# A change to a kernel

A Trainium2 kernel in raw Bass. Each change is traced through the code before it is run; then its result is given, and at the end why.

## The inputs

From the reference program:

~~~python
kernel_name = 'mk_seq_postln_d1_jaxref_r4_0ffbc5'
_drawn_inputs = setup_inputs
def setup_inputs(seed: int=0):
    np.random.seed(seed)
    _w = jnp.asarray
    def _L0_attn_setup():
        import math
        import jax, jax.numpy as jnp
        import numpy as np
        NUM_HEAD = 16
        EMB = 512
        HEAD_DIM = EMB // NUM_HEAD
        B, T = (2, 512)
        def get_slopes(n):
            start = 2 ** (-2 ** (-(math.log2(n) - 3)))
            return np.array([start * start ** i for i in range(n)], dtype=np.float32)
        key = jax.random.key(seed)
        ks = jax.random.split(key, 5)
        x = jax.random.normal(ks[0], (B, T, EMB), jnp.float32)
        def w(k, scale=0.02):
            return jax.random.normal(k, (EMB, EMB), jnp.float32) * scale
        return {'x': x, 'Wq': w(ks[1]), 'bq': jnp.zeros((EMB,), jnp.float32), 'Wk': w(ks[2]), 'bk': jnp.zeros((EMB,), jnp.float32), 'Wv': w(ks[3]), 'bv': jnp.zeros((EMB,), jnp.float32), 'Wo': w(ks[4], scale=0.02 / math.sqrt(24)), 'bo': jnp.zeros((EMB,), jnp.float32)}
    _L0_attn_in = _L0_attn_setup()
    def _L0_ffn_setup():
        import jax, jax.numpy as jnp
        import numpy as np
        D_MODEL = 512
        D_FF = 2048
        N_EXPERTS = 4
        B, S = (2, 512)
        key = jax.random.key(seed)
        ks = jax.random.split(key, 6)
        scale = 0.02
        return {'hidden_states': jax.random.normal(ks[0], (B, S, D_MODEL), dtype=jnp.float32), 'Wr': jax.random.normal(ks[1], (D_MODEL, N_EXPERTS), dtype=jnp.float32) * scale, 'br': jnp.zeros((N_EXPERTS,), dtype=jnp.float32), 'Wg': jax.random.normal(ks[2], (N_EXPERTS, D_MODEL, D_FF), dtype=jnp.float32) * scale, 'Wu': jax.random.normal(ks[3], (N_EXPERTS, D_MODEL, D_FF), dtype=jnp.float32) * scale, 'Wd': jax.random.normal(ks[4], (N_EXPERTS, D_FF, D_MODEL), dtype=jnp.float32) * scale}
    _L0_ffn_in = _L0_ffn_setup()
    _d = {'L0_attn_x': _L0_attn_in['x'], 'L0_attn_Wq': _L0_attn_in['Wq'], 'L0_attn_bq': _L0_attn_in['bq'], 'L0_attn_Wk': _L0_attn_in['Wk'], 'L0_attn_bk': _L0_attn_in['bk'], 'L0_attn_Wv': _L0_attn_in['Wv'], 'L0_attn_bv': _L0_attn_in['bv'], 'L0_attn_Wo': _L0_attn_in['Wo'], 'L0_attn_bo': _L0_attn_in['bo'], 'L0_ffn_Wr': _L0_ffn_in['Wr'], 'L0_ffn_br': _L0_ffn_in['br'], 'L0_ffn_Wg': _L0_ffn_in['Wg'], 'L0_ffn_Wu': _L0_ffn_in['Wu'], 'L0_ffn_Wd': _L0_ffn_in['Wd']}
    _x0 = _d['L0_attn_x']
    _d['L0_attn_x'] = jax.random.normal(jax.random.fold_in(jax.random.key(seed), 1), (4, 512, 512), dtype=_x0.dtype)
    del _x0
    return _d
def setup_inputs(seed=0):
    import zlib
    import numpy as np
    out = dict(_drawn_inputs(seed))
    spreads = {'L0_attn_bq': (0.0, 0.8),
     'L0_attn_bk': (0.0, 0.8),
     'L0_attn_bv': (0.0, 0.8),
     'L0_attn_bo': (0.0, 0.1),
     'L0_ffn_br': (0.0, 0.394)}
    factors = {'L0_attn_Wq': 8.0, 'L0_attn_Wk': 8.0, 'L0_attn_Wv': 4.601, 'L0_attn_Wo': 3.733}
    for name, (base, spread) in spreads.items():
        noise = np.random.default_rng([zlib.crc32(name.encode()), seed]).standard_normal(out[name].shape)
        drawn = base * np.exp(spread * noise) if base else spread * noise
        out[name] = jnp.asarray(drawn.astype(out[name].dtype))
    for name, factor in factors.items():
        out[name] = (out[name] * factor).astype(out[name].dtype)
    return out
~~~

## The kernel

This version passes the check below. Parts that the changes do not touch are left out, as marked.

~~~python
import math
from collections import deque
from contextlib import ExitStack
import numpy as np
import concourse.bass as bass
from concourse import mybir
F32 = mybir.dt.float32
F32R = mybir.dt.float32r
I32 = mybir.dt.int32
U32 = mybir.dt.uint32
ALU = mybir.AluOpType
ACT = mybir.ActivationFunctionType
AX_X = mybir.AxisListType.X
P = 128
NB, SEQ, D = 4, 512, 512
# ... lines 16 to 18 left out
KT = D // P
# ... lines 20 to 24 left out
NS = NT + NE - 1
# ... lines 26 to 36 left out
WK, WQ, WV, WO = range(4)
LOW, HIGH = {WQ: 0, WK: 3}, {WQ: 1, WK: 2}
LOW_PARTS = tuple(LOW.values())
STACKED = ((HIGH[WQ], HIGH[WK]), (LOW[WQ], HIGH[WK]), (HIGH[WQ], LOW[WK]))
FIRST = {WK: P, WQ: P, WV: 2 * P, WO: D}
# ... lines 42 to 62 left out
SPLIT_BY = {0: "K", 1: "Q", 3: "V", 9: "bv_wo"}
EQ, DIFF, EXPD, MAX, POS, TILES, TMP, W, FULL, PAST = range(10)
# ... lines 65 to 68 left out
def columns(n, part):
# ... lines 70 to 87 left out
def cost_of(job):
    kind, t = job[0], job[1]
    return {"xT": [53] * 4, "K": [213] * 12, "Q": [213] * 12, "V": [107] * 24, "bv_wo": [213] * 12,
            "OT": [53] * (3 if t // QT == LAST else 4), "OP": [213] * (9 if t // QT == LAST else 12),
            "x1t": [53] * 4, "logit": [107] * 8, "OT_last": [53] * 4, "OP_rest": [213] * 3}[kind]
class Plan:
    def __init__(self):
        self.number, self.bank, self.before, self.act_number = {}, {}, {}, {}
# ... lines 96 to 101 left out
    def add(self, job, banks, bank=None):
        n = len(self.number)
        self.number[job] = n + 1
        if bank is None:
            bank = n % banks
        self.bank[job] = bank
        self.before[job] = self.used.get(bank)
        self.used[bank] = job
        if job[0] not in ("bv_wo", "OP", "OP_rest", "logit"):
# ... lines 111 to 117 left out
def make_plan():
    plan = Plan()
    first = [("xT", 0, k) for k in range(KT)] + [("K", 0), ("Q", 0), ("V", 0, 0), ("V", 0, 1)]
    for n, job in enumerate(first):
        plan.add(job, 2, n if job[0] == "xT" else None)
        plan.flushed[job] = 0
# ... lines 124 to 126 left out
    def needs(job):
        kind, t = job[0], job[1]
        if kind == "xT":
            return [("x", t, job[2])]
        if kind in ("K", "Q", "V"):
            group = t * 2 if kind == "V" else t
            return [("read", "xT", group // GPB, k) for k in range(KT)] + [("split", kind)]
# ... lines 134 to 140 left out
        for job in pending:
# ... lines 142 to 148 left out
    def work(u, half, share):
# ... lines 150 to 152 left out
        while (left if last_half else budget > 0 and (left or queue)):
            if not left:
                order = sorted(queue, key=lambda j: rank(u, half, j))
                now_job = next((j for j in order if all(k in ready for k in needs(j))), None)
                if now_job is None:
                    return
                prior = plan.used.get(len(plan.number) % 2)
                if prior is not None and plan.flushed.get(prior, STEPS) + (1 - half) > u:
# ... lines 161 to 175 left out
    def rank(u, half, job):
        g = min(u // PER_GROUP, NG - 1)
        if job[0] in ("K", "Q"):
            later_rows = g % GPB == 2 and 0 < g // GPB < LAST
            return 3 if later_rows and kq_owed(g, u) / (2 * max(KQ_DUE - u % PER_GROUP, 1) - half) < 0.8 * SHARE[g // GPB][g % GPB] else 1
        if job[0] == "V" and g % GPB:
            return (3, 1, 3)[g % GPB - 1]
        return {"xT": 0, "OT": 0, "x1t": 1, "logit": 1 if g // GPB == LAST else 4}.get(job[0], 2)
    def kq_owed(g, u):
        later_kq = 2 * 12 * 213 if u - g * PER_GROUP < KQ_STEP and 0 < g < NG - 1 else 0
        now = sum(c for _, c in left) if left and now_job[0] in ("K", "Q") else 0
        return later_kq + now + sum(sum(cost_of(j)) for j in queue if j[0] in ("K", "Q"))
# ... lines 188 to 193 left out
    for u in range(STEPS):
# ... lines 195 to 207 left out
        if u < WORK:
# ... lines 209 to 211 left out
            if step == 0:
                if g == 0:
                    queue.extend([("K", 1), ("Q", 1), ("bv_wo", 0)])
                elif m == 0:
                    queue.appendleft(("V", g // 2, 1))
                elif m == 1 and b or g == 2:
                    queue.appendleft(("V", b * GPB // 2 + 1, 1))
# ... lines 219 to 221 left out
                if m == GPB - 1 and b + 1 < NB:
                    next_x = b + 1
                    queue.append(("V", (g + 1) // 2, 0))
            for j in range(QT):
                if next_x and ("x", next_x, j) in ready and ("xT", next_x, j) not in turned:
                    turned.append(("xT", next_x, j))
                    queue.appendleft(turned[-1])
            if m == 0 and g and step == VL:
                queue.append(("V", g // 2 + 1, 0))
            if step == KQ_STEP and 0 < g < NG - 1:
                if g == 1:
                    queue.extend([("K", 2), ("Q", 2), ("V", 1, 0)])
                else:
                    first = [j for j in queue if j[0] == "xT" or m == 0 and j[0] == "V"]
                    for j in first:
                        queue.remove(j)
                    queue.extendleft(reversed(first + [("K", g + 1), ("Q", g + 1)]))
# ... lines 239 to 254 left out
    plan.after_loop = []
    for bank in range(2, 6):
        plan.used.pop(bank, None)
    for job in list(queue):
        plan.add(job, 6)
        plan.after_loop.append(job)
    plan.tail = [("OT_last", 0)] + [("OP_rest", t) for t in range(T0, NT)] + [
        ("x1t", T0), ("x1t", T0 + 1), ("logit", T0), ("x1t", T0 + 2), ("logit", T0 + 1),
        ("x1t", T0 + 3), ("logit", T0 + 2), ("logit", T0 + 3)]
    for job in plan.tail:
        plan.add(job, 6)
    return plan
def build(nc, x, Wq, bq, Wk, bk, Wv, bv, Wo, bo, Wr, br, Wg, Wu, Wd,
          c_ident, c_dist, c_before, c_small, c_qscale, out):
    SLOPE = slopes()
    plan = make_plan()
# ... lines 271 to 273 left out
    with ExitStack() as ctx:
        ctx.enter_context(nc.allow_non_contiguous_dma(reason="small vectors laid across partitions"))
        def semaphore(name):
            return ctx.enter_context(nc.semaphore(name))
        banks = [ctx.enter_context(nc.psum_tensor(f"bank{i}", [P, 512], F32)) for i in range(8)]
        side_banks = banks[6:8] + banks[0:4]
# ... lines 280 to 320 left out
        w_hi = [p1.put(f"w_hi{n}", [P, KT, D], F32R) for n in range(3)]
        w_lo = [p1.put(f"w_lo{n}", [P, KT, D], F32R) for n in range(3)]
        after_kqv = p1.at
        w_hi.append(p1.put("w_hi3", [P, KT, D], F32R))
# ... lines 325 to 331 left out
        xT_hi = p1.put("xT_hi", [P, KT, SEQ], F32R)
# ... lines 333 to 358 left out
        before = early.put("before", [P, P], F32)
# ... lines 360 to 392 left out
        s_whi, s_wlo, s_wlo1 = semaphore("w_hi_done"), semaphore("w_lo_done"), semaphore("w_lo_by_pool")
# ... lines 394 to 407 left out
        s_side, s_side_act, s_side_dve = semaphore("side_done"), semaphore("side_hi_taken"), semaphore("side_taken")
# ... lines 409 to 432 left out
        def done(*job):
            return plan.number[job]
        W_ORDER = [(WK, 0), (WQ, 0), (WV, 0), (WK, 1), (WQ, 1), (WV, 1)]
        w_count = {w: n + 1 for n, w in enumerate(W_ORDER)}
        xT_count = {b: max(done("xT", b, k) for k in range(KT)) for b in range(NB)}
        kqv_done = max(done("K", NG - 1), done("Q", NG - 1), done("V", NG // 2 - 1, 1))
# ... lines 439 to 461 left out
        number, found = banks[2][:, 0:NS], route[:, POS, :, :].rearrange("p t e -> p (t e)")[:, 0:NS]
        def stack_rows(h, q_part, k_part):
            return qk[h * HD:(h + 1) * HD, q_part:k_part + 1:k_part - q_part, :].bitcast(F32)
        def sync(sp):
            def load_weight(n, part):
                cols = columns(n, part)
                w = {WK: Wk, WQ: Wq, WV: Wv, WO: Wo}[n]
# ... lines 469 to 472 left out
            def load_first_part(h, n, low):
                rows = slice(h * HD, (h + 1) * HD)
                for r, (q_part, k_part) in enumerate(STACKED):
                    part = k_part if n == WK else q_part
                    if (part in LOW_PARTS) == low:
                        sp.dma_start(stack[r * HD:(r + 1) * HD, h, 1 if n == WK else 0, :].bitcast(F32),
                                     qk[rows, part, :].bitcast(F32)).then_inc(s_stack[h], 16)
            def load_first_stack(h, n, job):
                sp.wait_ge(s_side_act, plan.act_number[job])
                load_first_part(h, n, False)
                sp.wait_ge(s_side_dve, plan.number[job])
                load_first_part(h, n, True)
            def load_stacks(hd):
                g, h = divmod(hd, GH)
                sp.wait_ge(s_side_dve, max(done("K", g), done("Q", g)))
# ... lines 488 to 524 left out
            load_weight(WK, 1)
            load_weight(WQ, 1)
            sp.dma_start(dist[:, :], c_dist).then_inc(s_const2, 16)
            sp.dma_start(before[:, :], c_before).then_inc(s_const2, 16)
# ... lines 529 to 532 left out
            for h in (0, 1):
                load_first_stack(h, WK, ("K", 0))
            for h in (0, 1):
                load_first_stack(h, WQ, ("Q", 0))
# ... lines 537 to 540 left out
            for u in range(STEPS):
                if is_head_step(u, ROW_AT):
                    load_row((u - ROW_AT) // PER_HEAD)
                for _ in range(2):
                    if (next_stack < NB * NH and plan.flushed[("Q", next_stack // GH)] <= u
# ... lines 546 to 548 left out
                for t in [job[1] for job in plan.taken_at[u] if job[0] == "OP" and job[1] < T0]:
                    sp.wait_ge(s_side_dve, done("OP", t))
# ... lines 551 to 575 left out
        def tensor(pe):
# ... lines 577 to 582 left out
            def side(job, i0, i1):
                kind, t = job[0], job[1]
                bank = side_banks[plan.bank[job]]
                prior = plan.before[job]
                if i0 == 0 and prior is not None:
                    pe.wait_ge(s_side_dve, plan.number[prior])
                if i0 == 0 and prior is None and plan.number[job] > KT:
# ... lines 590 to 594 left out
                if kind == "xT":
# ... lines 596 to 602 left out
                elif kind in ("K", "Q"):
                    n, m = {"K": WK, "Q": WQ}[kind], t % GPB
                    cols = slice(m * P, (m + 1) * P)
                    if i0 == 0:
                        pe.wait_ge(s_whi, w_count[n, part_of(n, m)])
# ... lines 608 to 611 left out
                        pe.wait_ge(s_side_dve, xT_count[t // GPB])
                    mm = products(bank[:, :], lambda k: w_hi[n][:, k, cols], lambda k: w_lo[n][:, k, cols],
                                  lambda k: xT_hi[:, k, :], lambda k: xT_lo[:, k, :], range(KT), i0, i1)
                elif kind == "V":
                    half = job[2]
                    heads = slice(t * 2 * P % D, t * 2 * P % D + 2 * P)
                    if i0 == 0:
                        if heads.stop <= FIRST[WV]:
                            pe.wait_ge(s_whi, w_count[WV, 0])
                            pe.wait_ge(s_wlo, WV + 1)
                        else:
                            pe.wait_ge(s_whi, w_count[WV, 1])
                            pe.wait_ge(s_wlo1, WV + 1)
                        pe.wait_ge(s_side_dve, xT_count[t * 2 // GPB])
                    for n in range(2):
                        j = slice((2 * half + n) * P, (2 * half + n + 1) * P)
                        a, b = max(i0 - 12 * n, 0), min(i1 - 12 * n, 12)
                        if a < b:
                            mm = products(bank[:, n * 2 * P:(n + 1) * 2 * P],
                                          lambda k: xT_hi[:, k, j], lambda k: xT_lo[:, k, j],
                                          lambda k: w_hi[WV][:, k, heads], lambda k: w_lo[WV][:, k, heads], range(KT), a, b)
                elif kind == "bv_wo":
# ... lines 634 to 636 left out
                    mm = products(bank[:, :], lambda k: oT_hi[:, k, :], lambda k: oT_lo[:, k, :],
                                  lambda k: w_hi[WO][:, k, :], lambda k: w_lo[WO][:, k, :], range(KT), i0, i1)
# ... lines 639 to 643 left out
                        mm = pe.transpose(bank[:, k * P:(k + 1) * P], o_tok[:, b % 2, i, k * P:(k + 1) * P], ident[:, :])
                elif kind == "OT_last":
                    pe.wait_ge(s_o, NB * NH)
                    for i in range(QT):
                        mm = pe.transpose(bank[:, i * P:(i + 1) * P], o_tok[:, LAST % 2, i, (KT - 1) * P:], ident[:, :])
                elif kind == "OP":
                    if i0 == 0:
                        pe.wait_ge(s_side_dve, done("OT", t))
                        pe.wait_ge(s_wo, 1)
                    mm = products(bank[:, :], lambda k: oT_hi[:, k, :], lambda k: oT_lo[:, k, :],
                                  lambda k: w_hi[WO][:, k, :], lambda k: w_lo[WO][:, k, :],
                                  range(KT if t < T0 else KT - 1), i0, i1)
                elif kind == "OP_rest":
                    pe.wait_ge(s_side_dve, done("OT_last", 0))
                    mm = products(bank[:, :], lambda k: oT_hi[:, t % QT, :], lambda k: oT_lo[:, t % QT, :],
                                  lambda k: w_hi[WO][:, k, :], lambda k: w_lo[WO][:, k, :], [KT - 1], i0, i1)
                elif kind == "x1t":
                    if i0 == 0:
                        pe.wait_ge(s_ln, t + 1)
                    for k in range(i0, i1):
                        mm = pe.transpose(bank[:, k * P:(k + 1) * P], x1_row(t)[:, k * P:(k + 1) * P], ident[:, :])
                else:
                    w2 = wr_split[:, :, :, :].rearrange("p k s e -> p k (s e)")
                    if i0 == 0:
                        pe.wait_ge(s_side_dve, done("x1t", t))
                        pe.wait_ge(s_wr, 1)
                    for q in range(i0, i1):
                        k, st = q // 2, (x1T_hi, x1T_lo)[q % 2][x1T_at(t)]
                        mm = pe.matmul(bank[:, 0:2 * NE], st[:, k, :], w2[:, k, :], start=(q == 0), stop=(q == 2 * KT - 1))
                if i1 == len(cost_of(job)):
                    mm.then_inc(s_side, 1)
            def unit_scores(u):
                hd, n = divmod(u, PER_HEAD)
                slot, bank = hd % NSTK, banks[u % 2]
                if n == 0:
                    pe.wait_ge(s_stack[slot], stack_count(hd))
                if u >= 2:
                    pe.wait_ge(s_biased, u - 1)
                for i, at, width in spans(QUERY_TILES[n]):
                    mm = pe.matmul(bank[:, at:at + width], q_stack[0:3 * HD, slot, i * P:(i + 1) * P],
                                   k_stack[0:3 * HD, slot, 0:width], start=True, stop=True)
                mm.then_inc(s_scores, 1)
            def unit_turned(u):
                hd, n = divmod(u, PER_HEAD)
                slot, bank = hd % NSTK, banks[2 + u % 2]
                if n == 0:
                    pe.wait_ge(s_rowin[hd % 2], 16 * (hd // 2 + 1))
                if u == 0:
                    pe.wait_ge(s_onesrow, 1)
                if u >= 2:
                    pe.wait_ge(s_exp, u - 1)
                for j, at, width in key_spans(KEY_TILES[n]):
                    mm = pe.matmul(bank[:, at:at + width], k_stack[:, slot, j * P:(j + 1) * P], q_stack[:, slot, j * P:SEQ],
                                   start=True, stop=True)
                mm.then_inc(s_sT, 1)
            def row_of_maxima(hd):
                pe.wait_ge(s_biased, (hd + 1) * PER_HEAD)
                pe.transpose(banks[2 + (hd + 1) % 2][0:QT, 2 * P:3 * P], neg_max[:, hd % NMAX, :], ident[:, :]).then_inc(s_maxT, 1)
            def unit_values(u):
                hd, n = divmod(u, PER_HEAD)
                g, h = divmod(hd, GH)
                bank = banks[4 + hd % 2]
                pe.wait_ge(s_pTlo, u + 1)
                if u % (2 * PER_GROUP) == 0:
                    pe.wait_ge(s_side_dve, max(done("V", g // 2, 0), done("V", g // 2, 1)))
                if u == 0:
                    pe.wait_ge(s_vones, 2 * QT)
                if n == 0 and hd >= 2:
                    pe.wait_ge(s_pvsum, hd - 1)
                opens, closes = KEY_TILES[0][0], KEY_TILES[-1][-1]
                for j, at, _ in key_spans(KEY_TILES[n]):
                    for part in (pT_hi, pT_lo):
                        for c0, c1 in ((0, opens * P), (opens * P, SEQ)) if j == 0 and part is pT_hi else ((j * P, SEQ),):
                            mm = pe.matmul(bank[0:VW, c0:c1], v[:, g // 2 % 2, j, g % 2 * GH + h, :],
                                           part[:, u % NP, at + c0 - j * P:at + c1 - j * P],
                                           start=(j == opens and part is pT_hi), stop=(j == closes and part is pT_lo))
                mm.then_inc(s_pv, 1)
            def head_values(hd):
                bank = banks[4 + hd % 2]
                pe.wait_ge(s_pvT, hd + 1)
# ... lines 724 to 731 stand in the diff
                if LAG <= u < U + LAG:
                    unit_turned(u - LAG)
                if is_head_step(u, ROW_AT):
                    row_of_maxima((u - ROW_AT) // PER_HEAD)
                if u < WORK:
                    for job, i0, i1 in plan.slices[u, 0]:
                        side(job, i0, i1)
                if u >= VL:
                    unit_values(u - VL)
                if u < WORK:
                    for job, i0, i1 in plan.slices[u, 1]:
                        side(job, i0, i1)
                if is_head_step(u, VL + PER_HEAD):
                    head_values((u - VL - PER_HEAD) // PER_HEAD)
            head_values(NB * NH - 1)
            def stay_awake(n):
                for _ in range(n):
                    pe.matmul(banks[4][:, :], up_w[0][0][:, 0, 0:P], up_w[0][0][:, 0:2, :].rearrange("p a f -> p (a f)"),
                              start=True, stop=True)
            pe.wait_ge(s_uphi, 2 * KT)
            pe.wait_ge(s_pvsum, NB * NH - 1)
            for job in plan.after_loop + plan.tail:
                side(job, 0, len(cost_of(job)))
                stay_awake({("OT", NT - 1): 6, ("OT_last", 0): 5, ("OP_rest", NT - 1): 7, ("x1t", T0 + 1): 9}.get(job, 0))
            pe.wait_ge(s_route, R_HOT)
            pe.wait_ge(s_counting, 1)
            hot = hot_pad[:, NT - 1:, :].rearrange("p t e -> p (t e)")
            pe.matmul(banks[1][:, 0:NT * NE], ones_r[:, :], hot, start=True, stop=True).then_inc(s_counts, 1)
            pe.matmul(banks[0][:, 0:NT * NE], before_r[:, :], hot, start=True, stop=True).then_inc(s_rank, 1)
            stay_awake(18)
            pe.wait_ge(s_placed, 2)
            for t in range(NT):
                if t % NB == 0:
                    pe.wait_ge(s_route, R_LANE + t // NB + 1)
                mm = pe.matmul(banks[2][:, 0:3 * SW], lane_hot[:, t, :], placed[:, t, :, :].rearrange("p k s -> p (k s)"),
                               start=(t == 0), stop=(t == NT - 1))
            mm.then_inc(s_listed, 1)
            stay_awake(28)
            registers = {}
            def split_rows(s):
                bank = banks[4 + s % 3]
                pe.wait_ge(s_rows[s], 16)
                if s >= 3:
                    pe.wait_ge(s_xsTlo, s - 2)
                for k in range(KT):
                    mm = pe.transpose(bank[:, k * P:(k + 1) * P], y[:, s, k * P:(k + 1) * P], ident[:, :])
                mm.then_inc(s_xsT, 1)
            def up_pair(c, pr):
                idx = c * NPAIR + pr
                bank = banks[U_BANKS[idx % 3]]
                if c == 0:
                    for s in (PAIRS[pr] if pr == 0 else ()) + (PAIRS[pr + 1] if pr + 1 < NPAIR else ()):
                        split_rows(s)
                if idx >= 3:
                    pe.wait_ge(s_h, idx - 2)
                if pr == 0:
                    pe.wait_ge(s_uphi, (c + 1) * NE * KT)
                    pe.wait_ge(s_uplo, up_pool_count(c, NE - 1))
                    if c:
                        pe.wait_ge(s_uplo_dve, c)
                for n, s in enumerate(PAIRS[pr]):
                    if c == 0:
                        pe.wait_ge(s_xsTlo, s + 1)
                        if s == 0:
                            pe.wait_ge(s_route, R_SLOT)
                        registers[s] = pe.alloc_register(f"slot{s}_expert")
                        pe.load(registers[s], slot_expert[0:1, s:s + 1])
                    at = pe.snap(registers[s], min_val=0, max_val=(NE - 1) * 2 * P) * 1
                    seq = [(a, w, k) for k in range(KT) for a, w in ((xsT_hi, 0), (xsT_lo, 0), (xsT_hi, 1))]
                    for q, (a, w, k) in enumerate(seq):
                        mm = pe.matmul(bank[:, n * 2 * P:(n + 1) * 2 * P], a[:, s, k, :],
                                       up_w[w][k][:, :, :].rearrange("p a f -> p (a f)")[:, bass.ds(at, 2 * P)],
                                       start=(q == 0), stop=(q == len(seq) - 1))
                mm.then_inc(s_up, 1)
            def transpose_pair(c, pr):
                idx = c * NPAIR + pr
                bank = banks[T_BANKS[idx % 2]]
                pe.wait_ge(s_h, idx + 1)
                if idx >= 2:
                    pe.wait_ge(s_hTlo, idx - 1)
# ... lines 812 to 848 left out
        def scalar(act):
            def split_weight(n, part):
                cols = columns(n, part)
# ... lines 852 to 855 left out
                act.activation(w_hi[n][:, :, cols], w_raw[:, n, :, cols], ACT.Copy).then_inc(s_whi, 1)
            def take(job):
# ... lines 858 to 860 left out
                bank = side_banks[plan.bank[job]]
                act.wait_ge(s_side, plan.number[job])
                if kind == "xT":
                    if t:
                        act.wait_ge(s_side, max(done("K", t * GPB - 1), done("Q", t * GPB - 1), done("V", t * GPB // 2 - 1, 1)))
                    hi = act.activation(xT_hi[:, :, job[2] * P:(job[2] + 1) * P],
                                        bank[:, :].rearrange("p (k n) -> p k n", k=KT), ACT.Copy)
                elif kind in ("K", "Q"):
                    n, m = {"K": WK, "Q": WQ}[kind], t % GPB
# ... lines 870 to 876 left out
                elif kind == "V":
# ... lines 878 to 917 left out
            def unit_split(u):
                n = sum(width for _, _, width in key_spans(KEY_TILES[u % PER_HEAD]))
# ... lines 920 to 942 left out
            for n, W_ in ((WK, Wk), (WQ, Wq)):
                act.dma_start(w_raw[:, n, :, columns(n, 0)],
                              W_.rearrange("(k p) n -> p k n", p=P)[:, :, columns(n, 0)]).then_inc(s_w[n, 0], 16)
            act.dma_start(qscale[:, :], c_qscale).then_inc(s_qscale, 16)
            act.dma_start(w_raw[:, WV, :, columns(WV, 0)],
                          Wv.rearrange("(k p) n -> p k n", p=P)[:, :, columns(WV, 0)]).then_inc(s_w[WV, 0], 16)
            split_weight(WK, 0)
            for k in range(KT):
                take(("xT", 0, k))
            split_weight(WQ, 0)
            take(("K", 0))
            split_weight(WV, 0)
            take(("Q", 0))
            split_weight(WK, 1)
            split_weight(WQ, 1)
            act.wait_ge(s_side_dve, done("Q", 0))
# ... lines 959 to 962 left out
            take(("V", 0, 0))
            take(("V", 0, 1))
# ... lines 965 to 981 left out
            def row_squares(n):
                act.wait_ge(s_side_dve, done("OP_rest", T0 + n))
# ... lines 984 to 1079 left out
        def vector(dve):
            def split_weight(n):
                cols = columns(n, 0)
                dve.wait_ge(s_whi, w_count[n, 0])
                dve.tensor_tensor(w_lo[n][:, :, cols], w_raw[:, n, :, cols], w_hi[n][:, :, cols].bitcast(F32),
                                  ALU.subtract).then_inc(s_wlo, 1)
            def take(job):
                kind, t = job[0], job[1]
                bank = side_banks[plan.bank[job]]
                if job in plan.act_number:
                    dve.wait_ge(s_side_act, plan.act_number[job])
                else:
                    dve.wait_ge(s_side, plan.number[job])
                if kind == "xT":
                    rows = slice(job[2] * P, (job[2] + 1) * P)
                    lo = dve.tensor_tensor(xT_lo[:, :, rows], bank[:, :].rearrange("p (k n) -> p k n", k=KT),
                                           xT_hi[:, :, rows].bitcast(F32), ALU.subtract)
                elif kind in ("K", "Q"):
                    n, m = {"K": WK, "Q": WQ}[kind], t % GPB
                    lo = dve.scalar_tensor_tensor(qk[:, LOW[n], :], bank[:, :], bias_col[:, n, m:m + 1],
                                                  qk[:, HIGH[n], :].bitcast(F32), ALU.add, ALU.subtract)
                elif kind == "V":
# ... lines 1102 to 1112 left out
                elif kind in ("OP", "OP_rest"):
                    dve.wait_ge(s_xbo, t + 1)
                    if kind == "OP_rest":
                        dve.wait_ge(s_side_dve, done("OP", t))
# ... lines 1117 to 1131 left out
                lo.then_inc(s_side_dve, 1)
            def moments(t):
                dve.wait_ge(s_side_dve, done("OP", t))
# ... lines 1135 to 1154 left out
            def unit_masked(u):
# ... lines 1156 to 1161 left out
                starts = [at // P for _, at, _ in key_spans(KEY_TILES[n])]
# ... lines 1163 to 1174 left out
            split_weight(WK)
            for k in range(KT):
                take(("xT", 0, k))
            split_weight(WQ)
            take(("K", 0))
            split_weight(WV)
            take(("Q", 0))
            take(("V", 0, 0))
            take(("V", 0, 1))
# ... lines 1184 to 1216 left out
            dve.wait_ge(s_side_dve, done("logit", NT - 1))
# ... lines 1218 to 1264 left out
            step(dve.tensor_scalar(row_token[:, :], number, -1.0, 0.0, ALU.add, ALU.max))
# ... lines 1266 to 1275 left out
            step(dve.tensor_scalar(found, number, 0.0, float(TRASH), ALU.is_equal, ALU.mult))
            step(dve.scalar_tensor_tensor(out_token[:, :], number, -1.0, found, ALU.add, ALU.add))
# ... lines 1278 to 1367 left out
        def gpsimd(pool):
# ... lines 1369 to 1378 left out
            def scale_q(part):
                cols = columns(WQ, part)
# ... lines 1381 to 1384 left out
            def split_weight(n):
                cols = columns(n, 1)
                pool.wait_ge(s_whi, w_count[n, 1])
                pool.tensor_tensor(w_lo[n][:, :, cols], w_raw[:, n, :, cols], w_hi[n][:, :, cols].bitcast(F32),
# ... lines 1389 to 1400 left out
            split_weight(WK)
# ... lines 1402 to 1405 left out
            pool.tensor_tensor(causal[:, :], before[:, :], ident[:, :], ALU.add).then_inc(s_summed, 1)
# ... lines 1407 to 1410 left out
            pool.tensor_copy(w_hi[WO][:, :, :], w_raw[:, WO, :, :]).then_inc(s_wo_hi, 1)
            pool.wait_ge(s_wo_hi, 1)
            pool.tensor_tensor(w_lo[WO][:, :, :], w_raw[:, WO, :, :], w_hi[WO][:, :, :].bitcast(F32),
# ... lines 1414 to 1420 left out
            pool.tensor_copy(before_r[:, :], before[:, :])
# ... lines 1422 to 1428 left out
            def add_bias_to_x(b, j):
                if j == 0:
                    pool.wait_ge(s_side_dve, max(done("bv_wo", 0), xT_count[b]))
# ... lines 1432 to 1455 left out
            def unit_low(u):
                n = sum(width for _, _, width in key_spans(KEY_TILES[u % PER_HEAD]))
# ... lines 1458 to 1592 left out
~~~

## The check

Each version is built for the chip and then run in the instruction-level simulator with its race detector on. The run must end, and the outputs must be finite and agree with the reference within bounds. A version can fail by a data race, a semaphore race, a deadlock, NaN or inf, wrong values, a read of memory that it has not written, or a refusal by the build. The simulator fills memory that was never written with NaN and refuses most reads of bytes that still belong to an earlier tile.

## Change 1, to the kernel above

~~~diff
--- before.py
+++ after.py
@@ -724,8 +724,16 @@
                 for i in range(QT):
                     mm = pe.transpose(bank[:, i * VW:(i + 1) * VW], pvT[:, i * P:(i + 1) * P], ident[0:VW, 0:VW])
                 mm.then_inc(s_back, 1)
+            def wake(n, columns):
+                for _ in range(n):
+                    pe.matmul(side_banks[plan.bank["V", 0, 1]][:, :], w_hi[WK][:, 0, 0:P], columns, start=True, stop=True)
             for job in list(plan.number)[0:KT + 4]:
                 side(job, 0, len(cost_of(job)))
+                if job == ("xT", 0, KT - 1):
+                    pe.wait_ge(s_whi, w_count[WK, 0])
+                    wake(3, w_hi[WK][:, :, 0:P])
+                if job == ("K", 0):
+                    wake(10, xT_hi[:, 0, :])
             for u in range(STEPS):
                 if u < U:
                     unit_scores(u)
~~~

### Trace

1. Hunk by hunk.
   - A new helper `wake(n, columns)` issues `n` matmuls into `side_banks[plan.bank["V", 0, 1]][:, :]`. The stationary operand is `w_hi[WK][:, 0, 0:P]`. No increment is attached.
   - In the loop over the first `KT + 4` jobs, after `("xT", 0, KT - 1)`, there is a wait on `s_whi` for `w_count[WK, 0]`, then `wake(3, w_hi[WK][:, :, 0:P])`.
   - After `("K", 0)`, there is `wake(10, xT_hi[:, 0, :])`.

2. Which bank is it? `first` is four xT jobs, then K, Q, V half 0 and V half 1. `plan.add(job, 2, n if job[0] == "xT" else None)` gives the xT jobs plan banks 0, 1, 2, 3. For the rest `bank = n % banks` with n = 4, 5, 6, 7 gives K 0, Q 1, V half 0 bank 0 and V half 1 bank 1. So `plan.bank["V", 0, 1]` is 1. `side_banks = banks[6:8] + banks[0:4]` makes it `banks[7]`. Earlier users of `banks[7]` are `("xT", 0, 1)`, number 2, then `("Q", 0)`, number 6, then V half 1, number 8.

3. Operands of the stationary side and the first moving side. `w_hi[WK]` columns 0 to P are written by ACT in `act.activation(w_hi[n][:, :, cols], ..., ACT.Copy).then_inc(s_whi, 1)`. `FIRST[WK]` is P, and `W_ORDER` puts `(WK, 0)` first, so `w_count[WK, 0]` is 1. The body of `columns` is left out, but part 0 serving the first key group fits 0:P. The added wait for 1 covers the bytes read. Both operands are SBUF F32R, as in the K products, and the output is 512 fp32 columns, one bank.

4. Shape of the first moving operand: `w_hi[WK][:, :, 0:P]` is [128, 4, 128], and the output is [128, 512]. The element counts agree at 512. Whether the builder insists on equal ranks is not in the printed lines; the Trainium skill does not say. This leaves some chance of a refusal but is not a finding.

5. Can the first wake stall for ever? ACT runs `split_weight(WK, 0)` before its first `take`, and that split feeds from a weight DMA, not from PE. PE is past all four transposes. The wait is met, so no deadlock arises here.

6. Does anything still read `banks[7]` when the first three wake matmuls write it? PE transposes x into it as job 2 and increments `s_side`. ACT reads it in `take(("xT", 0, 1))`: after `act.wait_ge(s_side, plan.number[job])`, the activation reads `bank[:, :]` into `xT_hi`. DVE reads it again in `tensor_tensor(xT_lo..., bank[:, :]..., xT_hi..., ALU.subtract)`, which then raises `s_side_dve` to 2.
   PE order is: transposes into banks 6, 7, 0, 1; wait `s_whi >= 1`; three matmuls into `banks[7]`. What holds them behind `s_side_dve >= 2`? In `side`, the wait on `plan.number[prior]` is for jobs with a prior; for `("Q", 0)` the prior is `("xT", 0, 1)`, giving `s_side_dve >= 2`. That wait is issued later than this wake. The K wait on `xT_count[0]`, which is 4, is also later. xT jobs have numbers 1 to 4, so `plan.number[job] > KT` does not select them, and plan banks 2 and 3 are unshared among them. Their own setup lines 596 to 602 are left out; no printed wait on DVE stands before the wake.

7. Does `s_whi >= 1` order ACT's read indirectly? ACT's stream is `split_weight(WK, 0)`, then `take(("xT", 0, k))` for k = 0 to 3. The value 1 is reached when the split completes, before ACT issues the read of `banks[7]`. So the semaphore proves that the split ended, not the later read. DVE's read follows ACT's by `s_side_act`, later still. On a usual schedule PE is released just as ACT begins xT 0, so the overwrite meets the reads of xT 1 or lands ahead of them. The PSUM page of the Trainium skill says that two engines on one bank and quadrant at once collide, with no hardware arbitration. The pair is unordered.

8. Values: an overwrite ahead of ACT would place weight products in `xT_hi` for rows 128 to 255 and spoil the result finitely. That is a consequence of the same fault.

9. Second wake, after K. K's start waits `s_side_dve` for `xT_count[0]`, so job 2's readers are done and `xT_hi[:, 0, :]` is complete. ACT next rewrites xT only for batch 1, much later, behind the K, Q and V jobs. `banks[7]` is then free until Q, whose own PE writes come after the wake in program order, and MATMULs complete in that order by the tensor engine page. Nobody reads the wake result. This place closes on the K wait.

10. V half 1 shares the bank, but its prior wait on Q's number is unchanged, and no wake follows Q. No semaphore counts change, since `wake` increments nothing.

11. Ranking: the unordered PE writes to `banks[7]` against the ACT and DVE reads of `("xT", 0, 1)` are present on every schedule. A refusal over the rank in step 4 is only possible. The forecast is a data race on `banks[7]`, with wrong values behind it.

Verdict before the run: it fails with a data race (chance of passing: 4 in 100).

### Result

The version failed with a data race.

~~~text
PsumBankConflict: PSUM bank conflict (core 0): PE WRITE(bank7) and the earlier Activation READ(bank7) both use PSUM bank 7, partitions 0-31, and nothing orders them: the earlier instruction is Activation instruction #7 and engine PE is only synchronized with Activation instructions through #5.
Prior Instruction I-2599 : ACT Activation wait:S[side_done]>=2 out=[dt.float32r@xT_hi_90_set+128:[[2048, 128], [512, 4], [1, 128]]] in=[dt.float32@bank7_set:[[512, 128], [1, 512]], 0, 1, 0] func=ActivationFunctionType.Copy  update:S[side_hi_taken]++1
Current Instruction I-6337 :  PE Matmult wait:S[w_hi_done]>=1 out=[dt.float32@bank7_set:[[512, 128], [1, 512]]] in=[dt.float32r@w_hi0_77_set:[[2048, 128], [512, 4], [1, 128]], dt.float32r@w_hi0_77_set:[[2048, 128], [1, 128]]] start_tensor_calc=True stop_tensor_calc=True tile_size=(128, 128) tile_position=(0, 0) 
~~~

## Trying a fix

Steps 6 and 7 found this fault: the first matmul of `wake(3, ...)` is I-6337, whose `w_hi_done` wait for 1 leaves it unordered with I-2599, ACT's bank 7 read for `("xT", 0, 1)`. The wakes need a bank without pending readers; `banks[4]` is idle here.

~~~diff
--- before.py
+++ after.py
@@ -727,5 +727,5 @@
             def wake(n, columns):
                 for _ in range(n):
-                    pe.matmul(side_banks[plan.bank["V", 0, 1]][:, :], w_hi[WK][:, 0, 0:P], columns, start=True, stop=True)
+                    pe.matmul(banks[4][:, :], w_hi[WK][:, 0, 0:P], columns, start=True, stop=True)
             for job in list(plan.number)[0:KT + 4]:
                 side(job, 0, len(cost_of(job)))
~~~

`side_banks` excludes `banks[4]`, so no x tile waits there to be read. Its first printed user, `unit_values`, writes from PE later, opening with `start=True`, which clears the written-bits left by the wakes. Readers follow that product. Operands keep the waits they share with K, and no count or space changes. The remaining risk is an unprinted early use of `banks[4]`, or a second fault hidden by the first. Chance of passing: 92 in 100.

The patched version passed the check.

The run confirms that the wakes on `banks[4]` leave no unordered access. It was not run on a chip. The patch cures the fault, adds no wait and keeps every wake in its place. That `banks[4]` is idle there rests partly on left-out lines. "clears the written-bits left by the wakes" is too wide: `unit_values` writes `bank[0:VW, c0:c1]`, so its `start=True` clears only the quadrants that those partitions touch.

## Why change 1 failed

The rule, from the PSUM page of the Trainium skill, is that two engines' accesses to one bank and quadrant need an order. Before the change, `banks[7]` was first rewritten by `("Q", 0)`, whose wait in `side` on its prior's number covers DVE's reading of x, and ACT's before it. On a chip the page gives `PSUM_COLLISION` and wrong reads if the two overlap, and an overwrite ahead of the read spoils `xT_hi`. Harm is therefore possible; not run.

The trace in hindsight. The forecast was right. Steps 6 and 7 decided it, and the plan bank 1, `banks[7]`, `w_count[WK, 0]` of 1 and prior number 2 on which they rest hold on a recount. Step 11's "present on every schedule" holds for the missing order, which is what it names; whether the accesses overlap depends on timing. Step 7's "On a usual schedule PE is released just as ACT begins xT 0" is not supported: the printed lines do not fix that timing, and the message calls ACT's read of xT 1 the earlier of the two accesses. Step 4's doubt about rank is settled, since the matmul reached the simulator with a [4, 128] moving pattern and the patched version passed with it. Step 3's guess about `columns` did not decide anything. Step 6 rested in part on left-out lines 596 to 602, and the message confirms that they hold no wait that orders ACT's read of xT 1 before the wake.

To carry over. When filler matmuls are added on a borrowed PSUM bank, list the reads and writes that other engines make in the same quadrants of that bank, before and after the filler, and check that each is ordered with it; a semaphore that the reader's engine raises before its read does not order that read.
